# A change to a kernel

A Trainium2 kernel in raw Bass. Each change is traced through the code before it is run; then its result is given, and at the end why.

## The inputs

From the reference program:

~~~python
kernel_name = 'mk_cond_resid_d2_seqx_r4_2a4fdc'
~~~

The reference program's inputs, by name, type and shape:

~~~text
x: float32 [2, 1024, 256]
itok_B_0_2: int32 [2]
itok_B_0_15: int32 [2]
L0_cond_expert_wi: float32 [4, 256, 1024]
L0_cond_expert_wo: float32 [4, 1024, 256]
L0_cond_share_wi: float32 [3, 256, 1024]
L0_cond_share_wo: float32 [3, 1024, 256]
L0_cond_gate_vecs: float32 [3, 4]
L0_cond_gate_w1: float32 [1024, 256]
L0_cond_gate_w2: float32 [256, 4]
L1_cond_fc1_w: float32 [1024, 256]
L1_cond_fc1_b: float32 [1024]
L1_cond_fc2_w: float32 [192, 1024]
L1_cond_fc2_b: float32 [192]
L1_cond_experts_w: float32 [16, 64, 1024]
L1_cond_experts_b: float32 [16, 64]
~~~

## The kernel

This version passes the check below. Parts that the changes do not touch are left out, as marked.

~~~python
import concourse.bass as bass
from concourse import mybir
from contextlib import ExitStack
def residual_moe_program(nc, x, itok_gate, itok_part, expert_wi, expert_wo, share_wi, share_wo, gate_vecs,
                         gate_w1, gate_w2, fc1_w, fc1_b, fc2_w, fc2_b, experts_w, experts_b, out):
    f32 = mybir.dt.float32
    f32r = mybir.dt.float32r
    i32 = mybir.dt.int32
    ALU = mybir.AluOpType
    ACT = mybir.ActivationFunctionType
    AX = mybir.AxisListType
    P = 128
    B, S, D = x.shape
    F = share_wi.shape[2]
    SHARED = fc2_w.shape[0]
    NSH = share_wi.shape[0]
    NE = expert_wi.shape[0]
    NPART = experts_w.shape[0]
    T = 512
    TB = S // T
    DK = D // P
    NF = F // P
    J = NF // 2
    SHARPNESS = 10.0
    REST = SHARED - P
    Q = 32
    NQ = P // Q
# ... lines 28 to 31 left out
    NP = len(PASSES)
    NS = J * NP
# ... lines 34 to 39 left out
    W_A11, W_A22, W_A12, W_S1, W_S2, W_S3, W_S4 = range(7)
    X_B11, X_B21, X_B22, X_T1, X_T2, X_T3, X_T4 = range(7)
    PRODUCTS = {"P1": (W_A11, X_B11, 0, True, False), "P2": (W_A12, X_B21, 0, False, True),
                "P6": (W_S2, X_T2, 1, True, True), "P7": (W_S3, X_T3, 1, True, False),
                "P4": (W_A22, X_T4, 1, False, True), "P5": (W_S1, X_T1, 2, True, False),
                "P3": (W_S4, X_B22, 2, False, True)}
    ORDER = ["P1", "P6", "P2", "P7", "P5", "P4", "P3"]
    BLOCK = {"11": (1, 0), "12": (1, 1), "21": (0, 0), "22": (0, 1)}
    USED = ["11", "21", "22", "12"]
    SUMS = ["U2", "U3", "22", "21", "12"]
# ... lines 50 to 58 stand in the diff
    def made_of(s):
        return ["11", "22", "21", "12"] if s else USED
    def up_count(s, name):
        return 4 + len(ORDER) * (s - 1) + ORDER.index(name) + 1 if s else 1 + USED.index(name)
    def sum_count(s, name):
        return len(SUMS) * (s - 1) + SUMS.index(name) + 1
    def made_count(s, blk):
        return 4 * s + made_of(s).index(blk) + 1
    def low_count(s, blk):
        return made_count(s, blk) - max(0, s - POOL_LOW)
# ... lines 69 to 77 left out
    with ctx:
        def sb(name, shape, dt=f32):
            return ctx.enter_context(nc.sbuf_tensor(name, shape, dt))
        def sem(name):
            return ctx.enter_context(nc.semaphore(name))
# ... lines 83 to 88 left out
        x_hi = sb("x_hi", [P, B, 7, T], f32r)
        x_lo = sb("x_lo", [P, B, 7, T], f32r)
        x_raw = sb("x_raw", [P, T])
# ... lines 92 to 126 left out
        held = nc.dram_tensor("held_share", [NSH, B, TB, P, DK * T], f32, kind="Internal").ap()
        held_x = nc.dram_tensor("held_x", [B, TB * DK, P, T], f32, kind="Internal").ap()
# ... lines 129 to 142 left out
        T_HOME = [one, one, [x_raw[:, :]] + one[:3], two]
# ... lines 144 to 147 left out
        def x_of(q, op):
            b11, b21, _, b22 = x_home(q)
            t1, t2, t3, t4 = T_HOME[q]
            return {X_B11: b11, X_B21: b21, X_B22: b22, X_T1: t1, X_T2: t2, X_T3: t3, X_T4: t4}[op]
# ... lines 152 to 156 left out
        out_ps = [[bank(f"out_ps{t}{k}") for k in range(DK)] for t in range(TB)]
# ... lines 158 to 173 left out
        x_kept = sem("x_kept")
        x_out = [sem(f"x_out{b}") for b in range(B)]
        zeros_made = sem("zeros_made")
        ident_made = sem("ident_made")
        x_turned = sem("x_turned")
        x_back = sem("x_back")
        raw_kept = sem("raw_kept")
        t_made = [sem(f"t_made{q}") for q in range(4)]
        xhi_done = [sem(f"xhi_done{q}") for q in range(4)]
        x_ready = [sem(f"x_ready{q}") for q in range(4)]
# ... lines 184 to 190 stand in the diff
        wu_hi_done = sem("wu_hi_done")
        wu_ready = sem("wu_ready")
        wd_hi_done = sem("wd_hi_done")
        wd_ready = sem("wd_ready")
        rows_hi_done = sem("rows_hi_done")
        rows_ready = sem("rows_ready")
        up_done = sem("up_done")
        p1_saved = sem("p1_saved")
        sum_done = sem("sum_done")
        gelu_done = sem("gelu_done")
# ... lines 201 to 236 left out
        def _(sp):
# ... lines 238 to 255 left out
            def load_x(t):
                src = x[1, t * T:(t + 1) * T, :].rearrange("(j i) (k q c) -> i j k q c", i=Q, k=DK, q=NQ)
                for k in range(DK):
                    for q in range(NQ):
                        dst = mix[q * Q:(q + 1) * Q, TB + t, k, :].rearrange("i (j c) -> i j c", c=Q)
                        sp.dma_start(dst, src[:, :, k, q, :]).then_inc(x_blocks[t], 16)
# ... lines 262 to 293 left out
            def load_raw(j):
# ... lines 295 to 298 left out
                up = back[:, 0, :].rearrange("p (k n c) -> p k n c", k=DK, c=Q)
# ... lines 300 to 302 left out
                for q in range(NQ):
                    part = slice(q * Q, (q + 1) * Q)
                    if j == J:
                        src = experts_w[bass.ds(e_idx[1], 1), :, :]\
                            .rearrange("a (d i) (f q c) -> i (a d) f q c", i=Q, q=NQ, c=Q)
                        for d in range(DJ - SJ):
                            sp.dma_start(rows[part, :, d, :], src[:, d, :, q, :]).then_inc(raw_in[1], 16)
                        continue
                    for k in range(DK):
                        sp.dma_start(up[part, k, :, :], fc1_w[wide, k * P + q * Q:k * P + (q + 1) * Q]
# ... lines 313 to 338 left out
            def keep_x(b):
# ... lines 340 to 342 left out
                else:
                    sp.wait_ge(x_kept, 3)
                    for i, src in enumerate([back[:, 0, :], back[:, 1, :], x_raw[:, :], back[:, 2, :]]):
                        sp.dma_start(held_x[0, i], src).then_inc(x_out[0], 16)
            def load_back(b, o):
                block = MIX_ORDER[b][o]
                t, k = divmod(block, DK)
                if b == 0 and o == 0:
                    sp.wait_ge(held_out[0], 16 * 5)
                    sp.wait_ge(held_out[1], 16 * 5)
                    sp.wait_ge(x_out[1], 16)
                    sp.wait_ge(turned_out[1], 16 * (J + 1))
                elif b == 0 and o == 2:
                    sp.wait_ge(held_out[0], 16 * 6)
                    sp.wait_ge(held_out[1], 16 * 6)
                    sp.wait_ge(gate_sums[1], 6)
                elif b == 0:
                    sp.wait_ge(mix_step, 1 if o == 1 else 2)
                elif o == 0:
                    sp.wait_ge(mix_step, 3)
                elif o == 1:
                    sp.wait_ge(wu_ready, set_count(L1_SET, 1))
                elif o == 2:
                    sp.wait_ge(x_ready_pool[2], 7)
                else:
                    sp.wait_ge(wu_ready, set_count(L1_SET, 3))
                for i in [2, 3, 0, 1]:
                    src = held[i, b, t, :, k * T:(k + 1) * T] if i < NSH else held_x[b, block]
                    sp.dma_start(MIX_HOME[b][o][i], src).then_inc(held_in[4 * b + o], 16)
# ... lines 372 to 384 left out
            for it in range(NS):
# ... lines 386 to 413 left out
                    load_raw(RAW_AT.index(it))
                if it == 28:
                    load_back(0, 0)
                if it == 30:
                    load_back(0, 1)
                if it == 32:
                    load_back(0, 3)
                if it == 33:
                    load_back(0, 2)
# ... lines 423 to 430 stand in the diff
                    load_back(1, 3)
                if j == J - 1 and PASSES[p][2] == "share":
                    hold(p, 0)
                if it in (46, 47):
                    for n in range(2):
                        store(0, 2 * (it - 46) + n)
            for n in range(4):
                store(1, n)
            sp.wait_ge(out_stored, 16 * 4 * B)
        @block.gpsimd
        def _(pool):
            def weight_sums(m, j):
# ... lines 443 to 446 left out
                pool.tensor_tensor(s3, a11, a21, ALU.subtract).then_inc(w_sums, 1)
                pool.wait_ge(w_sums, before + 1)
                pool.tensor_tensor(s2, s1, a11, ALU.subtract).then_inc(w_sums, 1)
                pool.wait_ge(w_sums, before + 3)
                pool.tensor_tensor(s4, a12, s2, ALU.subtract).then_inc(w_sums, 1)
            def up_low(m, j):
                pool.wait_ge(wu_hi_done, set_count(m, j))
                pool.tensor_tensor(wu_lo[:, j, :, :], stage_up[:, j, 1:8, :], wu_hi[:, j, :, :].bitcast(f32),
                                   ALU.subtract).then_inc(wu_ready, 1)
            def down_low(m, j):
                fs = slice(2 * j, 2 * j + 2)
                pool.wait_ge(wd_hi_done, dn_count(m, j))
                pool.tensor_tensor(wd_lo[:, fs, :], stage_dn[:, fs, :], wd_hi[:, fs, :].bitcast(f32),
                                   ALU.subtract).then_inc(wd_ready, 1)
            def rows_low(j):
                fs = slice(2 * j, 2 * j + 2)
                pool.wait_ge(rows_hi_done, j + 1)
                pool.tensor_tensor(wd_lo[:, fs, SHARED:D], rows_v[:, fs, :], wd_hi[:, fs, SHARED:D].bitcast(f32),
                                   ALU.subtract).then_inc(rows_ready, 1)
            def x_sum(q, op):
                b11, b21, b12, b22 = x_home(q)
                t1, t2, t3, t4 = T_HOME[q]
                if q == 1:
                    pool.wait_ge(x_back, 4)
                elif op == X_T1:
                    pool.wait_ge(mix_step, max(mixed(q, 0), mixed(q, 2)))
                    if q == 2:
                        pool.wait_ge(x_out[0], 16 * 4)
                elif op == X_T4:
                    pool.wait_ge(mix_step, mixed(q, 1))
                else:
                    pool.wait_ge(mix_step, max(mixed(q, 2), mixed(q, 3)))
                    if q == 2:
                        pool.wait_ge(mix_step, 4)
                if op in (X_T2, X_T4):
                    pool.wait_ge(t_made[q], 1 if op == X_T2 else 2)
                dst, a, b = {X_T1: (t1, b12, b11), X_T2: (t2, b22, t1), X_T3: (t3, b22, b12), X_T4: (t4, b21, t2)}[op]
                pool.tensor_tensor(dst, a, b, ALU.subtract).then_inc(t_made[q], 1)
            def x_low(q, op):
                pool.wait_ge(xhi_done[q], X_MADE[q].index(op) + 1)
                pool.tensor_tensor(x_lo[:, X_BATCH[q], op, :], x_of(q, op), x_hi[:, X_BATCH[q], op, :].bitcast(f32),
                                   ALU.subtract).then_inc(x_ready_pool[q], 1)
            def x_as_whole():
                pool.wait_ge(x_ready_pool[1], len(LOW_POOL[1]))
                pool.wait_ge(x_ready[1], len(LOW_DVE[1]))
                for n, op in enumerate([X_B11, X_B21, X_B22]):
                    pool.tensor_tensor(back[:, n, :], x_hi[:, 0, op, :].bitcast(f32), x_lo[:, 0, op, :].bitcast(f32),
                                       ALU.add).then_inc(x_kept, 1)
            def mixture(b, o):
                _, _, third, whole = MIX_HOME[b][o]
                pool.wait_ge(third_done, 4 * b + o + (0 if b else 1))
                pool.tensor_tensor(third, third, whole, ALU.add).then_inc(part_done, 1)
            def last_low(s):
                n = ring(s, "12")
                pool.wait_ge(hi_done, made_count(s, "12"))
                pool.tensor_tensor(hid_lo[:, n, :], c12[:, :], hid_hi[:, n, :].bitcast(f32), ALU.subtract)\
                    .then_inc(hid_pool, 1)
            pool.memset(zeros[:, :], 0.0).then_inc(zeros_made, 1)
            pool.memset(ones[:, :], 1.0).then_inc(ident_made, 1)
            pool.memset(ident[:, :], 0.0).then_inc(ident_made, 1)
            pool.wait_ge(ident_made, 2)
# ... lines 508 to 516 stand in the diff
                weight_sums(0, j)
# ... lines 518 to 529 stand in the diff
                    rows_low(ROWS_SPLIT[it])
                if it == 1:
                    for op in (X_T1, X_T2, X_T3, X_T4):
                        x_sum(1, op)
                if it == 2:
                    for op in LOW_POOL[1]:
                        x_low(1, op)
                if it == 6:
                    x_as_whole()
                if it in MIX:
                    mixture(0, MIX[it])
                if it == 30:
                    x_low(2, X_B11)
                if it == 32:
                    x_low(2, X_B21)
                if it == 34:
# ... lines 546 to 564 stand in the diff
                    for op in (X_T2, X_T3):
                        x_sum(3, op)
                    x_low(3, X_B22)
                    x_sum(3, X_T4)
                    x_low(3, X_T4)
        @block.tensor
        def _(pe):
            def product(ps, hi_w, lo_w, hi_m, lo_m, start, stop):
                pe.matmul(ps, hi_w, hi_m, start=start, stop=False, skip_group_check=True)
                pe.matmul(ps, hi_w, lo_m, start=False, stop=False, skip_group_check=True)
                return pe.matmul(ps, lo_w, hi_m, start=False, stop=stop, skip_group_check=True)
            def wait_x(q, op):
                if op in LOW_DVE[q]:
                    pe.wait_ge(x_ready[q], LOW_DVE[q].index(op) + 1)
                elif op in LOW_POOL[q]:
                    pe.wait_ge(x_ready_pool[q], LOW_POOL[q].index(op) + 1)
            def first(blk):
                c, t = BLOCK[blk]
                ps = [up_ps[0], up_ps[1], up_ps[2], aux_ps][USED.index(blk)]
                for k in range(DK):
                    w = 2 * k + c
                    b, op = [[(0, X_B11), (0, X_B21)], [(1, 0), (0, X_B22)]][t][k]
                    if blk == "11" and k == 0:
                        pe.wait_ge(first_w, 1)
# ... lines 589 to 598 stand in the diff
            def up(s, name):
                if s >= NS:
                    return
                p, j = divmod(s, J)
                m, b, _, _ = PASSES[p]
                w, op, n, start, stop = PRODUCTS[name]
                if name == "P1":
                    if p == FIRST_PASS[m] or p == 1 and j == 0:
                        pe.wait_ge(wu_ready, set_count(m, j))
                    pe.wait_ge(hid_ready, low_count(s - 1, "11"))
                if name == "P6":
                    if s == 1:
                        pe.wait_ge(hid_ready, low_count(0, "21"))
                    else:
                        pe.wait_ge(sum_done, sum_count(s - 1, "21"))
                if name == "P5":
                    if s == 1:
                        pe.wait_ge(hid_ready, low_count(0, "22"))
                    else:
                        pe.wait_ge(sum_done, sum_count(s - 1, "12"))
                if name == "P2":
                    pe.wait_ge(p1_saved, s)
                if name == "P7":
                    pe.wait_ge(sum_done, sum_count(s, "U2"))
                if name == "P4":
                    pe.wait_ge(sum_done, sum_count(s, "U3"))
                if name == "P3":
                    pe.wait_ge(sum_done, sum_count(s, "22"))
                if s in X_STEP:
                    wait_x(X_STEP.index(s), op)
                product(up_ps[n][:, :], wu_hi[:, j, w, :], wu_lo[:, j, w, :], x_hi[:, b, op, :], x_lo[:, b, op, :],
                        start, stop).then_inc(up_done, 1)
            def down(s, blk, k):
                if s < 0:
                    return
                p, j = divmod(s, J)
                m = PASSES[p][0]
                c, t = BLOCK[blk]
                f = 2 * j + c
                if k == 0:
                    if blk == "11":
                        if p == FIRST_PASS[m]:
                            pe.wait_ge(wd_ready, dn_count(m, j))
                        if p == ROWS_PASS:
                            pe.wait_ge(rows_ready, j + 1)
                    if blk == "12" and s >= POOL_LOW:
                        pe.wait_ge(hid_pool, s - POOL_LOW + 1)
                    else:
                        pe.wait_ge(hid_ready, low_count(s, blk))
                    if j == 0 and p and blk in ("11", "22"):
                        pe.wait_ge(out_taken[t], evacuated(t, p - 1))
                if s == 0:
                    pe.wait_ge(t_made[0], 4 if (blk, k) == ("11", 1) else 3)
                cols = slice(k * P, (k + 1) * P)
                n = ring(s, blk)
                start = j == 0 and blk in ("11", "22")
                stop = j == J - 1 and blk in ("21", "12")
                mm = product(out_ps[t][k][:, :], wd_hi[:, f, cols], wd_lo[:, f, cols], hid_hi[:, n, :],
# ... lines 657 to 662 stand in the diff
                        pe.wait_ge(x_loaded[2 * t + j // 2], 16)
                    mm = pe.transpose(out_ps[t][k][:, j * P:(j + 1) * P], nat_x[:, t, j, k * P:(k + 1) * P],
                                      ident[:, :])
                mm.then_inc(x_turned, 1)
            def turn_y(b, n):
                t, k = divmod(n, DK)
                pe.wait_ge(out_taken[t], evacuated(t, L1_PASS + b))
                if b or n:
                    pe.wait_ge(y_rows, 4 * b + n)
                else:
# ... lines 673 to 696 left out
            pe.wait_ge(zeros_made, 1)
            warm(6)
            pe.wait_ge(ident_made, 3)
            for k in range(DK):
                turn_x(0, k)
            for k in range(DK):
                turn_x(1, k)
            warm(2)
            first("11")
            first("21")
# ... lines 707 to 712 stand in the diff
                down(it, "11", 0)
                up(it + 1, "P6")
                down(it, "11", 1)
                up(it + 1, "P2")
                down(it, "21", 0)
                up(it + 1, "P7")
                if it == 28:
                    gate_first(0)
                down(it, "21", 1)
                if it == 45:
# ... lines 723 to 725 left out
                up(it + 1, "P5")
                down(it, "22", 0)
                up(it + 1, "P4")
                if it == 28:
                    gate_second(0)
                down(it, "22", 1)
                up(it + 1, "P3")
# ... lines 733 to 738 left out
                down(it, "12", 0)
                if it == NS - 1:
                    turn_y(1, 0)
                down(it, "12", 1)
# ... lines 743 to 745 left out
        def _(act):
# ... lines 747 to 753 left out
            def save_p1(s):
                act.wait_ge(up_done, up_count(s, "P1"))
# ... lines 756 to 759 left out
                act.copy(p1_copy[:, :], up_ps[0][:, :]).then_inc(p1_saved, 1)
            def high(s, blk):
                c, _ = BLOCK[blk]
                f = 2 * (s % J) + c
                if s == 0:
                    act.wait_ge(up_done, up_count(0, blk))
                    src = [up_ps[0], up_ps[1], up_ps[2], aux_ps][USED.index(blk)][:, :]
                elif blk == "11":
                    act.wait_ge(up_done, up_count(s, "P2"))
                    src = up_ps[0][:, :]
                else:
                    act.wait_ge(sum_done, sum_count(s, blk))
                    src = {"22": c22, "21": c21, "12": c12}[blk][:, :]
                if s >= L1_STEP:
                    g = s - L1_STEP
                    if blk == "11":
                        act.wait_ge(sum_done, sum_count(s, "U2"))
                        dst = p1_copy[:, :]
                    else:
                        dst = src
                    if g == 0 and blk == "11":
                        act.wait_ge(bias_loaded, 16 * (1 + 3 * B))
                    act.activation(dst, src, ACT.Gelu, bias=b1[:, f:f + 1]).then_inc(gelu_done, 1)
                    act.wait_ge(gelu_done, 4 * g + made_of(s).index(blk) + 1)
                    src = dst
# ... lines 785 to 787 left out
                dst = hid_hi[:, ring(s, blk), :]
                if s < L1_STEP:
                    act.activation(dst, src, ACT.Relu).then_inc(hi_done, 1)
                else:
                    act.copy(dst, src).then_inc(hi_done, 1)
            def up_high(m, j):
# ... lines 794 to 796 left out
                if m:
                    act.wait_ge(up_done, up_count(J * (FIRST_PASS[m] - 1) + j, "P3"))
                act.copy(wu_hi[:, j, :, :], stage_up[:, j, 1:8, :]).then_inc(wu_hi_done, 1)
            def down_high(m, j):
# ... lines 801 to 804 left out
                act.copy(wd_hi[:, fs, :], stage_dn[:, fs, :]).then_inc(wd_hi_done, 1)
            def rows_high(j):
# ... lines 807 to 810 left out
                act.copy(wd_hi[:, fs, SHARED:D], rows_v[:, fs, :]).then_inc(rows_hi_done, 1)
            def x_highs(q, *ops):
                for op in ops:
                    if op in (X_T1, X_T2, X_T3, X_T4):
                        act.wait_ge(t_made[q], 1 + [X_T1, X_T2, X_T3, X_T4].index(op))
                    elif q == 1:
                        act.wait_ge(x_back, 4)
                        act.wait_ge(up_done, 4)
                    else:
                        act.wait_ge(mix_step, mixed(q, {X_B11: 0, X_B21: 1, X_B22: 3}[op]))
                    act.copy(x_hi[:, X_BATCH[q], op, :], x_of(q, op)).then_inc(xhi_done[q], 1)
# ... lines 822 to 826 left out
            def take_out(p, t):
                _, b, kind, i = PASSES[p]
                s = J * p + J - 1
                act.wait_ge(down_done, used_count(s, "21" if t == 0 else "12"))
                if kind == "share":
                    if p:
                        act.wait_ge(held_out[t], 16 * (2 * i + b))
                    else:
                        act.wait_ge(x_ready[1], len(LOW_DVE[1]))
                        act.wait_ge(x_ready_pool[1], len(LOW_POOL[1]))
                        act.wait_ge(x_out[1], 16)
                    for c in range(B):
                        if t == 0 and p > GATE_PASSES[c][0]:
                            act.wait_ge(gate_sums[c], DK * sum(g < p for g in GATE_PASSES[c]))
                    for k in range(DK):
                        op = act.copy(spill[:, DK * t + k, :], out_ps[t][k][:, :])
                else:
                    if t == 0:
                        act.wait_ge(pair_step, 5 * B)
                    for k in range(DK):
                        op = act.activation(mix[:, TB * b + t, k, :], out_ps[t][k][:, :], ACT.Copy,
                                            scale=pair_w[:, b, 0:1])
                op.then_inc(out_taken[t], 1)
            def y_copy(b, n):
                t, k = divmod(n, DK)
                if b == 0 and n == 0:
                    act.wait_ge(wu_ready, set_count(L1_SET, J - 1))
                    act.wait_ge(x_ready[3], len(LOW_DVE[3]))
                    act.wait_ge(x_ready_pool[3], len(LOW_POOL[3]))
                    act.wait_ge(mix_step, 4 * B)
                act.wait_ge(y_turned, 4 * b + n + 1)
                act.copy(nat_y[:, TB * b + t, :, k * P:(k + 1) * P],
                         aux_ps[:, :].rearrange("p (j c) -> p j c", c=P)).then_inc(y_rows, 1)
            def exp_of_logits(b):
                act.wait_ge(gate_step, GATE_STEPS * b + 2)
                act.activation(gate_exp[:, b, :], aux_ps[:, 0:4], ACT.Exp, bias=gate_bias[:, b:b + 1])\
                    .then_inc(gate_exp_done, 1)
            def gate_relu(b):
                act.wait_ge(gate_up, b + 1)
                act.activation(gate_hid[:, :, :].rearrange("p k n -> p (k n)"), aux_ps[:, 0:DK * P], ACT.Relu)\
                    .then_inc(gate_hid_done, 1)
# ... lines 868 to 875 stand in the diff
            act.copy(wu_hi[:, J - 1, 0:4, :], stage_up[:, 0, 0:4, :]).then_inc(first_hi, 1)
            first_high(1)
            act.wait_ge(x_turned, 3)
            act.copy(x_raw[:, :], out_ps[1][0][:, :]).then_inc(raw_kept, 1)
            first_high(2)
            first_high(3)
            up_high(0, 1)
            down_high(0, 0)
            high(0, "11")
            x_highs(0, X_T1, X_T2)
            high(0, "21")
            x_highs(0, X_T3, X_T4)
            high(0, "22")
            for it in range(NS):
                p, j = divmod(it, J)
                s = it + 1
                if s < NS:
                    save_p1(s)
                if it == 40:
                    exp_of_logits(1)
                high(it, "12")
                if it == 41:
                    x_highs(3, X_B11)
                if it == 42:
                    x_highs(3, X_T1)
                if it == 43:
                    x_highs(3, X_B21, X_T4)
                if j == 0 and p and PASSES[p - 1][2] in ("share", "first"):
                    take_out(p - 1, 1)
                if it in UP_SPLIT:
                    up_high(*UP_SPLIT[it])
                if s < NS:
                    high(s, "11")
                if it == 2:
                    act.wait_ge(pair_step, 2 * B)
                    for b in range(B):
                        act.activation(pair_exp[:, b, :], gv[:, b, :], ACT.Exp, scale=SHARPNESS,
                                       bias=pair_bias[:, b:b + 1]).then_inc(pair_exp_done, 1)
                if it in DN_SPLIT:
                    down_high(*DN_SPLIT[it])
                if it in ROWS_SPLIT:
                    rows_high(ROWS_SPLIT[it])
                if it == 2:
                    x_highs(1, X_T2, X_T1)
                if it == 28:
# ... lines 921 to 928 stand in the diff
                    take_out(p, 0)
                if s < NS:
                    high(s, "22")
                if it in (45, 46):
                    y_copy(0, 2 * (it - 45))
                if s < NS:
                    high(s, "21")
                if it == 1:
                    x_highs(1, X_B11, X_B21, X_B22)
                if it == 2:
                    x_highs(1, X_T3, X_T4)
                if it == 28:
                    exp_of_logits(0)
                if it == 30:
                    x_highs(2, X_B11)
                if it == 32:
# ... lines 945 to 952 stand in the diff
                    third(1, 1)
                if it == 41:
                    third(1, 3)
                if it == 42:
                    x_highs(3, X_B22, X_T2, X_T3)
                if it in (45, 46):
                    y_copy(0, 2 * (it - 45) + 1)
            for n in range(4):
                y_copy(1, n)
        @block.vector
        def _(dve):
            def total(s, name):
                if name == "U2":
                    dve.wait_ge(p1_saved, s)
                    dve.wait_ge(up_done, up_count(s, "P6"))
# ... lines 968 to 970 left out
                elif name == "U3":
                    dve.wait_ge(up_done, up_count(s, "P7"))
                    dve.wait_ge(sum_done, sum_count(s, "U2"))
                    out_, ps, other = u3, up_ps[1], u2
                elif name == "22":
                    dve.wait_ge(up_done, up_count(s, "P5"))
                    dve.wait_ge(sum_done, sum_count(s, "U3"))
                    out_, ps, other = c22, up_ps[2], u3
                elif name == "21":
                    dve.wait_ge(up_done, up_count(s, "P4"))
                    out_, ps, other = c21, up_ps[1], u2
                else:
                    dve.wait_ge(up_done, up_count(s, "P3"))
# ... lines 984 to 987 left out
            def low(s, blk):
# ... lines 989 to 991 left out
                if s < L1_STEP:
                    src = {"11": up_ps[0], "22": c22, "21": c21, "12": c12}[blk]
                    if s == 0:
                        src = [up_ps[0], up_ps[1], up_ps[2], aux_ps][USED.index(blk)]
                    dve.scalar_tensor_tensor(out=hid_lo[:, n, :], in0=src[:, :], scalar=0.0, in1=hi, op0=ALU.max,
                                             op1=ALU.subtract).then_inc(hid_ready, 1)
                else:
                    src = {"11": p1_copy, "22": c22, "21": c21, "12": c12}[blk]
                    dve.tensor_tensor(hid_lo[:, n, :], src[:, :], hi, ALU.subtract).then_inc(hid_ready, 1)
            def take_out(p, t):
                _, b, kind, _ = PASSES[p]
                s = J * p + J - 1
                dve.wait_ge(down_done, used_count(s, "21" if t == 0 else "12"))
                if kind == "last" and b == 0 and t == 0:
                    dve.wait_ge(bias_loaded, 16 * (1 + 3 * B))
                for k in range(DK):
                    dst = mix[:, TB * b + t, k, :]
                    if kind == "second":
                        if k == 0:
                            dve.wait_ge(out_taken[t], evacuated(t, p - 1))
                        op = dve.scalar_tensor_tensor(out=dst, in0=out_ps[t][k][:, :], scalar=pair_w[:, b, 1:2],
                                                      in1=dst, op0=ALU.mult, op1=ALU.add)
                    else:
                        op = dve.scalar_tensor_tensor(out=dst, in0=out_ps[t][k][:, :], scalar=b2[:, b, k:k + 1],
                                                      in1=dst, op0=ALU.add, op1=ALU.add)
                op.then_inc(out_taken[t], 1)
# ... lines 1018 to 1034 left out
            def token():
# ... lines 1036 to 1039 left out
                for k in range(DK):
                    dve.scalar_tensor_tensor(out=gate_token[:, k:k + 1], in0=out_ps[0][k][:, 0:1],
# ... lines 1042 to 1082 left out
            def mixture(b, o, *steps):
                t, k = divmod(MIX_ORDER[b][o], DK)
                at = mix[:, TB * b + t, k, :]
                s0, s1, s2, whole = MIX_HOME[b][o]
                n = 4 * b + o
                for step in steps:
                    if step == 0:
                        dve.wait_ge(gate_step, GATE_STEPS * (b + 1))
                        dve.wait_ge(held_in[n], 16 * 4)
                        dve.scalar_tensor_tensor(out=s2, in0=s2, scalar=gate[:, b, 3:4], in1=whole, op0=ALU.mult,
                                                 op1=ALU.add).then_inc(mix_part, 1)
                    elif step == 1:
                        if (b, o) == (1, 0):
                            dve.wait_ge(mix_part, 2 * n + 1)
                        else:
                            dve.wait_ge(part_done, n + 1 - b)
                        if t == 1:
                            dve.wait_ge(out_taken[1], evacuated(1, GATE_PASSES[b][-1] if b else 5))
                        dve.scalar_tensor_tensor(out=at, in0=at, scalar=gate[:, b, 0:1], in1=s2, op0=ALU.mult,
                                                 op1=ALU.add).then_inc(mix_part, 1)
                    elif step == 2:
                        dve.wait_ge(mix_part, 2 * n + 1 + b)
                        dve.scalar_tensor_tensor(out=at, in0=s0, scalar=gate[:, b, 1:2], in1=at, op0=ALU.mult,
                                                 op1=ALU.add).then_inc(mix_part, 1)
                    else:
                        dve.wait_ge(mix_part, 2 * n + 2 + b)
                        dve.scalar_tensor_tensor(out=at, in0=s1, scalar=gate[:, b, 2:3], in1=at, op0=ALU.mult,
                                                 op1=ALU.add).then_inc(mix_step, 1)
            def x_lows(q, *ops):
                for op in ops:
                    dve.wait_ge(xhi_done[q], X_MADE[q].index(op) + 1)
                    dve.tensor_tensor(x_lo[:, X_BATCH[q], op, :], x_of(q, op), x_hi[:, X_BATCH[q], op, :].bitcast(f32),
# ... lines 1115 to 1124 stand in the diff
                    dve.wait_ge(raw_kept, 1)
                    dve.tensor_tensor(t1, x_raw[:, :], out_ps[0][0][:, :], ALU.subtract).then_inc(t_made[0], 1)
                elif op == X_T2:
                    dve.wait_ge(t_made[0], 1)
                    dve.tensor_tensor(t2, out_ps[1][1][:, :], t1, ALU.subtract).then_inc(t_made[0], 1)
                elif op == X_T3:
                    dve.tensor_tensor(t3, out_ps[1][1][:, :], x_raw[:, :], ALU.subtract).then_inc(t_made[0], 1)
                else:
                    dve.wait_ge(t_made[0], 2)
                    dve.tensor_tensor(t4, out_ps[0][1][:, :], t2, ALU.subtract).then_inc(t_made[0], 1)
# ... lines 1135 to 1141 left out
                    dve.wait_ge(turned_out[1], 16 * j)
                if j < J:
                    dve.wait_ge(raw_in[0], 16 * NQ * DK * (j + 1))
                    dve.transpose(back[:, 2, :], back[:, 0, :]).then_inc(turned, 1)
                    dve.wait_ge(raw_in[1], 16 * NQ * 4 * (j + 1))
                else:
                    dve.wait_ge(raw_in[1], 16 * NQ * (4 * J + DJ - SJ))
                dve.transpose(back[:, 3, :], back[:, 1, :]).then_inc(turned, 1)
            first_low(0)
            dve.wait_ge(first_hi, 1)
# ... lines 1152 to 1157 stand in the diff
            first_sum(X_T3)
            first_sum(X_T4)
            low(0, "11")
            x_lows(0, X_T1, X_T2)
            low(0, "21")
            x_lows(0, X_T3, X_T4)
            low(0, "22")
            for it in range(NS):
                p, j = divmod(it, J)
                s = it + 1
                if j == 0 and p - 1 in (5, 10):
                    take_out(p - 1, 1)
                if it == 40:
                    gate_maximum(1)
                if s < NS:
# ... lines 1173 to 1182 stand in the diff
                    low(s, "11")
                if it == 1:
                    pair_bias_steps()
                if it == 3:
                    pair_weight_steps()
                if it == 41:
                    mixture(1, 1, 1, 2)
                if it == 42:
                    mixture(1, 2, 3)
                    mixture(1, 3, 1)
                if s < NS:
                    total(s, "U3")
                    if s >= L1_STEP:
                        low(s, "11")
                    total(s, "22")
                if it == 39:
                    token()
# ... lines 1200 to 1205 stand in the diff
                if s < NS:
                    total(s, "12")
                if it == 28:
                    gate_maximum(0)
                if s < NS:
                    low(s, "21")
                if it == 28:
                    gate_softmax(0)
                if j == 0 and p - 1 in GATE_PASSES[0] + GATE_PASSES[1] and p - 1 not in (6, 9):
                    gate_terms(p - 1)
                if it == 0:
                    for t in range(TB):
                        for k in range(DK):
                            x_back_turn(t, k)
                if it == 1:
                    x_lows(1, X_B11, X_B21, X_B22)
                if it == 2:
                    x_lows(1, X_T2, X_T1)
# ... lines 1224 to 1235 stand in the diff
            take_out(NP - 1, 1)
_INS = ['x', 'itok_B_0_2', 'itok_B_0_15', 'L0_cond_expert_wi', 'L0_cond_expert_wo', 'L0_cond_share_wi',
        'L0_cond_share_wo', 'L0_cond_gate_vecs', 'L0_cond_gate_w1', 'L0_cond_gate_w2', 'L1_cond_fc1_w',
        'L1_cond_fc1_b', 'L1_cond_fc2_w', 'L1_cond_fc2_b', 'L1_cond_experts_w', 'L1_cond_experts_b']
def kernel(**inputs):
    import numpy as _np
    import concourse.bacc as _bacc
    from concourse import mybir as _mybir
    from concourse.bass_utils import run_bass_kernel_spmd as _run
    nc = _bacc.Bacc("TRN2", target_bir_lowering=False, num_devices=1)
# ... lines 1246 to 1255 left out
~~~

## The check

Each version is built for the chip and then run in the instruction-level simulator with its race detector on. The run must end, and the outputs must be finite and agree with the reference within bounds. A version can fail by a data race, a semaphore race, a deadlock, NaN or inf, wrong values, a read of memory that it has not written, or a refusal by the build. The simulator fills memory that was never written with NaN and refuses most reads of bytes that still belong to an earlier tile.

## Change 1, to the kernel above

~~~diff
--- before.py
+++ after.py
@@ -50,9 +50,9 @@
     RING = 5
     X_BATCH = [0, 1, 0, 1]
     X_MADE = [[X_T1, X_T2, X_T3, X_T4], [X_B11, X_B21, X_B22, X_T2, X_T1, X_T3, X_T4],
-              [X_B11, X_B21, X_T1, X_T2, X_T3, X_T4, X_B22], [X_B11, X_T1, X_B22, X_T2, X_T3, X_B21, X_T4]]
+              [X_B11, X_B21, X_T1, X_B22, X_T2, X_T3, X_T4], [X_B11, X_T1, X_B22, X_T2, X_T3, X_B21, X_T4]]
     LOW_DVE = [[X_T1, X_T2, X_T3, X_T4], [X_B11, X_B21, X_B22, X_T2, X_T1], [], [X_T2, X_T3, X_B21]]
-    LOW_POOL = [[], [X_T3, X_T4], [X_B11, X_B21, X_T1, X_T2, X_T3, X_T4, X_B22],
+    LOW_POOL = [[], [X_T3, X_T4], [X_B11, X_B21, X_T1, X_B22, X_T2, X_T3, X_T4],
                 [X_B11, X_T1, X_B22, X_T4]]
     X_STEP = [1, J, L1_STEP, L1_STEP + J]
     POOL_LOW = L1_STEP + 1
@@ -184,7 +184,6 @@
         x_ready_pool = [sem(f"x_ready_pool{q}") for q in range(4)]
         first_x_hi = sem("first_x_hi")
         first_x = sem("first_x")
-        first_x_pool = sem("first_x_pool")
         w_sums = sem("w_sums")
         first_hi = sem("first_hi")
         first_w = sem("first_w")
@@ -423,8 +422,8 @@
                 if it == 35:
                     load_back(1, 0)
                 if it == 39:
+                    load_back(1, 1)
                     load_back(1, 2)
-                    load_back(1, 1)
                 if it == 40:
                     load_rows()
                 if it == 41:
@@ -508,9 +507,6 @@
             pool.affine_select(out=ident[:, :], in_=ident[:, :], compare_op=ALU.not_equal, fill=1.0, base=0,
                                pattern=[[-1, P]], channel_multiplier=1).then_inc(ident_made, 1)
             weight_sums(0, 1)
-            pool.wait_ge(first_x_hi, 3)
-            pool.tensor_tensor(x_lo[:, 1, 0, :], x_raw[:, :], x_hi[:, 1, 0, :].bitcast(f32), ALU.subtract)\
-                .then_inc(first_x_pool, 1)
             up_low(0, 1)
             down_low(0, 0)
             for j in (2, 3, 0):
@@ -518,12 +514,12 @@
             for it in range(NS):
                 if it >= POOL_LOW:
                     last_low(it)
-                if it == 42:
-                    mixture(1, 3)
                 if it in UP_SPLIT:
                     if UP_SPLIT[it][0]:
                         weight_sums(*UP_SPLIT[it])
                     up_low(*UP_SPLIT[it])
+                if it == 39:
+                    x_low(2, X_T4)
                 if it in DN_SPLIT:
                     down_low(*DN_SPLIT[it])
                 if it in ROWS_SPLIT:
@@ -546,19 +542,20 @@
                     x_sum(2, X_T1)
                     x_low(2, X_T1)
                 if it == 36:
-                    for op in (X_T2, X_T3, X_T4):
-                        x_sum(2, op)
+                    x_sum(2, X_T2)
+                    x_low(2, X_B22)
                 if it == 37:
-                    for op in (X_T2, X_T3):
-                        x_low(2, op)
+                    x_sum(2, X_T3)
+                    x_low(2, X_T2)
                 if it == 38:
-                    for op in (X_T4, X_B22):
-                        x_low(2, op)
+                    x_sum(2, X_T4)
+                    x_low(2, X_T3)
                 if it == 40:
                     mixture(1, 1)
                 if it == 41:
                     x_low(3, X_B11)
                     mixture(1, 2)
+                    mixture(1, 3)
                     x_sum(3, X_T1)
                 if it == 42:
                     x_low(3, X_T1)
@@ -589,10 +586,7 @@
                     if blk == "11":
                         pe.wait_ge(first_x, k + 1)
                     if blk == "22":
-                        if k == 0:
-                            pe.wait_ge(first_x_pool, 1)
-                        else:
-                            pe.wait_ge(first_x, 3)
+                        pe.wait_ge(first_x, 3 + k)
                     mm = product(ps[:, :], wu_hi[:, J - 1, w, :], wu_lo[:, J - 1, w, :], x_hi[:, b, op, :],
                                  x_lo[:, b, op, :], k == 0, k == DK - 1)
                 mm.then_inc(up_done, 1)
@@ -657,6 +651,22 @@
                              hid_lo[:, n, :], start, stop)
                 if k == DK - 1:
                     mm.then_inc(down_done, 1)
+            def last_operands(it):
+                down(it, "11", 0)
+                down(it, "11", 1)
+                up(it + 1, "P1")
+                down(it, "21", 0)
+                down(it, "21", 1)
+                up(it + 1, "P6")
+                down(it, "22", 0)
+                up(it + 1, "P2")
+                down(it, "22", 1)
+                up(it + 1, "P7")
+                up(it + 1, "P5")
+                down(it, "12", 0)
+                up(it + 1, "P4")
+                down(it, "12", 1)
+                up(it + 1, "P3")
             def turn_x(t, k):
                 for j in range(T // P):
                     if k == 0 and j % 2 == 0:
@@ -707,6 +717,9 @@
             first("22")
             first("12")
             for it in range(NS):
+                if it == X_STEP[3] - 1:
+                    last_operands(it)
+                    continue
                 up(it + 1, "P1")
                 if it == 40:
                     gate_second(1)
@@ -868,8 +881,8 @@
             def first_high(n):
                 t, k = divmod(n, DK)
                 act.wait_ge(x_turned, n + 1)
-                dst = x_hi[:, 1, 0, :] if n == 2 else x_hi[:, 0, [X_B11, X_B21, None, X_B22][n], :]
-                act.copy(dst, out_ps[t][k][:, :]).then_inc(first_x_hi, 1)
+                b, op = [(0, X_B11), (0, X_B21), (1, 0), (0, X_B22)][n]
+                act.copy(x_hi[:, b, op, :], out_ps[t][k][:, :]).then_inc(first_x_hi, 1)
             load_first()
             first_high(0)
             act.wait_ge(up_loaded[0], 32)
@@ -921,8 +934,14 @@
                     gate_relu(0)
                 if it in MIX:
                     third(0, MIX[it])
+                if it == 36:
+                    x_highs(2, X_B22)
                 if it == 37:
-                    x_highs(2, X_T2, X_T3)
+                    x_highs(2, X_T2)
+                if it == 38:
+                    x_highs(2, X_T3)
+                if it == 39:
+                    x_highs(2, X_T4)
                 if it == 41:
                     third(1, 2)
                 if j == J - 1 and PASSES[p][2] in ("share", "first"):
@@ -945,8 +964,6 @@
                     x_highs(2, X_B21)
                 if it == 34:
                     x_highs(2, X_T1)
-                if it == 37:
-                    x_highs(2, X_T4, X_B22)
                 if it == 39:
                     gate_relu(1)
                 if it == 40:
@@ -1115,10 +1132,11 @@
                                       ALU.subtract).then_inc(x_ready[q], 1)
             def first_low(n):
                 t, k = divmod(n, DK)
-                op = [X_B11, X_B21, None, X_B22][n]
+                b, op = [(0, X_B11), (0, X_B21), (1, 0), (0, X_B22)][n]
                 dve.wait_ge(first_x_hi, n + 1)
-                dve.tensor_tensor(x_lo[:, 0, op, :], out_ps[t][k][:, :], x_hi[:, 0, op, :].bitcast(f32),
-                                  ALU.subtract).then_inc(first_x, 1)
+                src = x_raw[:, :] if n == 2 else out_ps[t][k][:, :]
+                dve.tensor_tensor(x_lo[:, b, op, :], src, x_hi[:, b, op, :].bitcast(f32), ALU.subtract)\
+                    .then_inc(first_x, 1)
             def first_sum(op):
                 t1, t2, t3, t4 = T_HOME[0]
                 if op == X_T1:
@@ -1152,6 +1170,7 @@
             dve.tensor_tensor(wu_lo[:, J - 1, 0:4, :], stage_up[:, 0, 0:4, :], wu_hi[:, J - 1, 0:4, :].bitcast(f32),
                               ALU.subtract).then_inc(first_w, 1)
             first_low(1)
+            first_low(2)
             first_low(3)
             first_sum(X_T1)
             first_sum(X_T2)
@@ -1173,10 +1192,10 @@
                     total(s, "U2")
                 if it == 40:
                     gate_softmax(1)
+                if it == 40:
+                    take_out(9, 1)
                 if it < POOL_LOW:
                     low(it, "12")
-                if it == 40:
-                    take_out(9, 1)
                 if it == 28:
                     gate_terms(6)
                 if s < L1_STEP:
@@ -1200,6 +1219,13 @@
                     gate_terms(9)
                 if s < NS:
                     total(s, "21")
+                if it == 40:
+                    mixture(1, 0, 0)
+                if it == 41:
+                    mixture(1, 1, 3)
+                if it == 42:
+                    mixture(1, 3, 2)
+                if s < NS:
                     low(s, "22")
                 if j == J - 1 and PASSES[p][2] in ("second", "last"):
                     take_out(p, 0)
@@ -1224,12 +1250,11 @@
                 if it in MIX:
                     mixture(0, MIX[it], 1, 2, 3)
                 if it == 40:
-                    mixture(1, 0, 0, 1, 2, 3)
+                    mixture(1, 0, 1, 2, 3)
                 if it == 41:
-                    mixture(1, 1, 3)
                     mixture(1, 2, 1, 2)
                 if it == 42:
-                    mixture(1, 3, 2, 3)
+                    mixture(1, 3, 3)
                     x_lows(3, X_T2, X_T3, X_B21)
                 if it in TURN_AT:
                     turn(TURN_AT.index(it))
~~~

### Trace

1. Hunks in diff order.
   - `X_MADE[2]` and `LOW_POOL[2]` move X_B22 from seventh to fourth.
   - `first_x_pool` is dropped.
   - SP issues `load_back(1, 1)` before `load_back(1, 2)` at it 39.
   - Pool loses its x_lo[:,1,0] subtraction, takes `x_low(2, X_T4)` at it 39, spreads the q=2 sums and lows over its 36 to 38, and runs `mixture(1, 3)` at it 41.
   - PE: `first("22")` waits on `first_x`. `last_operands` replaces the loop body at it 43.
   - ACT: `first_high` is rewritten. The q=2 highs go to its 36 to 39.
   - DVE: `first_low(2)` is new. `take_out(9, 1)` precedes `low(40, "12")`. Some mixture steps move before `low(s, "22")`.

2. Startup. `first_low(0..3)` raises `first_x` to 1, 2, 3, 4. `first("11")` waits for 1 and 2. `first("22")` waits `3 + k`, so 3 and 4. "21" and "12" follow them in PE order and reuse the same operands. Does `first_low(2)` read x_raw before it is written? ACT issues `act.copy(x_raw...)` and then `first_high(2)`, which makes the third `first_x_hi` increment. The Trainium skill's PSUM page calls the ScalarE queue strict FIFO, and the wait for 3 comes from the instruction after the x_raw copy. x_lo[:,1,0] is next written by `x_lows(1, X_B11...)`, whose `xhi_done[1]` follows ACT's wait for `up_done` 4, so the PE reads are over. The order holds.

3. Removing Pool's `wait_ge(first_x_hi, 3)`: the next Pool work is `up_low(0, 1)`, which waits on `wu_hi_done`. Neither it nor `down_low` reads x_hi or x_raw. Pool's later write of x_raw, X_T1 of q=2, waits for `x_out[0]` 64 and mix_step, far behind DVE's startup reads. Nothing depended on the removed wait.

4. Counts for q=2. ACT order is B11 (30), B21 (32), T1 (34), B22 (36), T2 (37), T3 (38), T4 (39), which equals `X_MADE[2]`. Pool lows run B11, B21, T1, B22 (36), T2 (37), T3 (38), T4 (39), which equals `LOW_POOL[2]`. Pool sums are T1 (34), T2 (36), T3 (37), T4 (38), so `t_made[2]` is 1, 2, 3, 4, as ACT expects. PE waits for T4 at 7 and B22 at 4. All indices agree.

5. Can step 40's operands deadlock? Since it 28, 40, 46 and 47 and the pass numbers fit J=4 and NS=48, L1_STEP is 40. At it 39 PE runs P1, P6, P2, P7, P5, P4. P4 needs Pool's T4 low, which needs ACT's T4 high at it 39. That high sits after `high(40, "11")`, which needs only P2(40) and U2(40), and before `high(40, "22")`. P4 is not needed to reach it. T3's low is a whole iteration earlier. Pool's `up_low` ahead of T4 needs ACT's `up_high`, which stands before `high(40, "11")`. No cycle appears.

6. ACT at it 36: `x_highs(2, X_B22)` waits `mixed(2, 3)` before `high(37, "22")`. Could DVE's fourth mixture come at the end of it 36? Then DVE would sit in `low(37, "22")` waiting for ACT, a cycle. The keys of MIX are left out. The before-version has ACT waiting for T2 in the middle of it 37, so the mixture is at 36 or earlier. The data of (0,3) is requested at it 32, and (1,0) waits mix_step 3 at it 35. Printed lines do not show key 36, so this stays open but unproven.

7. SP swap. (1,1) waits `wu_ready` for set (L1,1), and (1,2) waits `x_ready_pool[2]` 7. Did (1,1) lean on the other's wait? Its own wait names stage set 1 and (1,3)'s names set 3, which matches homes in staging memory; MIX_HOME is left out. For (1,2), the seventh low is now T4; Pool FIFO issue puts the others before it, and all seven increments must have completed, so every T home has been read.

8. Mixture counts. After batch 0 `mix_part` is 8. For n=4, steps 0, 1, 2 give 9, 10, 11, and the waits are 9, 10, 11. For n=5, steps 1, 2 give 12, 13; step 3 waits `2*5+2+1` = 13. For n=6: 14, 15, with step 3 waiting for 15. For n=7: step 1 gives 16, step 2 waits 16 and gives 17, step 3 waits 17. mix_step still runs 5, 6, 7, 8. Splitting the calls around `low` preserves every value.

9. Pool `mixture(1, 3)` at it 41 waits `third_done` 7, from ACT `third(1, 3)` late in it 41. Does ACT need later Pool work first? It needs `high(42, "22")` and `high(42, "21")`, hence PE through P4(42). PE's down(41,"12") needs `hid_pool` 1, given by `last_low(41)` at the head of Pool's it 41. `held_in[7]` needs set (L1,3), which the unchanged ACT position already required before it 42. X_T1's sum then follows, and ACT asks for it only at it 42. It closes.

10. `last_operands(43)`. Ups are P1, P6, P2, P7, P5, P4, P3, equal to ORDER; downs finish 11, 21, 22, 12, as in the loop, so `up_done` and `down_done` counts hold. Does P1(44), now behind down(43,"11"), close a cycle with ACT? ACT at 43 does `save_p1(44)`, then the B21 and T4 highs, for which DVE waits at the end of it 42. down(43,"11") needs low(43,"11"), earlier in DVE's it 42, and `wd_ready` for j=3. If that split were at ACT's it 43 it would follow `high(44, "11")`, which needs P2(44), behind down(43,"11") in the old order too; so it lies earlier. P1 then releases ACT.

11. Rest of that body: down(43,"21") and ("22") use lows of it 42. down(43,"12") needs `last_low(43)`, whose Pool predecessor x_low(3,X_T4) is freed by ACT after P1. P7 and P5 need U2(44) and sum "12"(43), P4 needs U3(44), P3 needs "22"(44), which needs P5. Reuse of five hid slots by step 44 reaches back to (42,"12"), (43,"11"), (43,"22"), (43,"21"), all consumed without needing P3(44). Skipped branches are for other values of it, among them 28, 40 and 45. Some omitted branches cannot be checked.

12. `take_out(9, 1)` before `low(40, "12")`: it waits for down(39,"12"), fed by low(39,"12") in the preceding iteration. `mixture(1, 0, 0)` at it 40 waits for the gate made just before on DVE and for held_in[4], asked for at it 35. Both close.

13. Weighing: no printed line gives a certain fault. The riskiest new access is DVE's read of x_raw in `first_low(2)`, closed by `dve.wait_ge(first_x_hi, n + 1)`. The residual risk is a deadlock from the hidden MIX keys, or an overlap of homes. The forecast is a pass.

Verdict before the run: it passes the check (chance of passing: 80 in 100).

### Result

The version passed the check.

## Why change 1 passed

A near version failed with a data race:

~~~text
PsumBankConflict: PSUM bank conflict (core 0): Activation READ(out_ps10) and the earlier DVE READ(out_ps10) both use PSUM bank 5, partitions 0-31, and nothing orders them: the earlier instruction is DVE instruction #4 and engine Activation is only synchronized with DVE instructions through #0.
Prior Instruction I-5404 : DVE TensorTensor wait:S[first_x_hi]>=3 out=[dt.float32r@x_lo_set+3584:[[7168, 128], [1, 512]]] in=[dt.float32@out_ps10_set:[[512, 128], [1, 512]], dt.float32@x_hi_set+3584:[[7168, 128], [1, 512]]] op=AluOpType.subtract  update:S[first_x]++1
[cut]
~~~

From that version to this one:

~~~diff
--- before.py
+++ after.py
@@ -515,10 +515,10 @@
                 if it >= POOL_LOW:
                     last_low(it)
-                if it == 39:
-                    x_low(2, X_T4)
                 if it in UP_SPLIT:
                     if UP_SPLIT[it][0]:
                         weight_sums(*UP_SPLIT[it])
                     up_low(*UP_SPLIT[it])
+                if it == 39:
+                    x_low(2, X_T4)
                 if it in DN_SPLIT:
                     down_low(*DN_SPLIT[it])
@@ -889,7 +889,8 @@
             act.copy(wu_hi[:, J - 1, 0:4, :], stage_up[:, 0, 0:4, :]).then_inc(first_hi, 1)
             first_high(1)
+            act.wait_ge(x_turned, 3)
+            act.copy(x_raw[:, :], out_ps[1][0][:, :]).then_inc(raw_kept, 1)
             first_high(2)
             first_high(3)
-            act.copy(x_raw[:, :], out_ps[1][0][:, :]).then_inc(raw_kept, 1)
             up_high(0, 1)
             down_high(0, 0)
@@ -907,6 +908,4 @@
                     exp_of_logits(1)
                 high(it, "12")
-                if it == 39:
-                    x_highs(2, X_T4)
                 if it == 41:
                     x_highs(3, X_B11)
@@ -942,4 +941,6 @@
                 if it == 38:
                     x_highs(2, X_T3)
+                if it == 39:
+                    x_highs(2, X_T4)
                 if it == 41:
                     third(1, 2)
@@ -1134,6 +1135,7 @@
                 b, op = [(0, X_B11), (0, X_B21), (1, 0), (0, X_B22)][n]
                 dve.wait_ge(first_x_hi, n + 1)
-                dve.tensor_tensor(x_lo[:, b, op, :], out_ps[t][k][:, :], x_hi[:, b, op, :].bitcast(f32),
-                                  ALU.subtract).then_inc(first_x, 1)
+                src = x_raw[:, :] if n == 2 else out_ps[t][k][:, :]
+                dve.tensor_tensor(x_lo[:, b, op, :], src, x_hi[:, b, op, :].bitcast(f32), ALU.subtract)\
+                    .then_inc(first_x, 1)
             def first_sum(op):
                 t1, t2, t3, t4 = T_HOME[0]
~~~

The easiest place to break was the startup read for x_lo[:,1,0], which this change moves from Pool to DVE. Here `src = x_raw[:, :] if n == 2 else out_ps[t][k][:, :]` keeps DVE off out_ps[1][0]. At startup ACT alone reads that bank: first `act.copy(x_raw[:, :], out_ps[1][0][:, :])`, then `first_high(2)`. DVE's subtraction waits for `first_x_hi` 3, the increment of the copy that follows the x_raw copy on ACT's queue.

The near version read `out_ps[t][k]` for n == 2 and issued ACT's x_raw copy after `first_high(3)`. Its message shows I-5404, waiting for first_x_hi>=3 and reading out_ps10 in PSUM bank 5. An Activation read of the same bank was ordered after DVE only through #0. That read is likely the late x_raw copy; the printed part does not show it. Nothing makes that copy wait for first_low(2).

The rule comes from the message, and the Trainium skill's PSUM page agrees: two engines on one bank and quadrant collide even when both only read. The other low parts read banks that ACT has finished with: `first_high(3)` reads out_ps[1][1] and raises first_x_hi to 4 before `first_low(3)` reads it.

On a chip. No chip run of this version is shown, and a pass in the simulator leaves that open.

The trace in hindsight. The forecast was right. Step 2 decided it by ordering the x_raw copy before DVE's read. It never asked about the bank that the near version hit.

Step 10 is false in "the B21 and T4 highs, for which DVE waits at the end of it 42": `x_lows(3, X_T2, X_T3, X_B21)` waits for B21, sixth in `X_MADE[3]`; T4 belongs to Pool's `x_low(3, X_T4)`. Step 5 is too narrow in saying that `high(40, "11")` "needs only P2(40) and U2(40)": at step 40 it also waits for `bias_loaded`.

Steps 6, 7, 10 and 11 rested partly on left-out lines: the MIX keys, MIX_HOME, the split tables and the ring formula. The pass settles, for the simulator, the deadlock doubt of step 6 and the overlap doubt of step 7.

To carry over. When a startup subtraction moves from Pool to VectorE, check whether its source is the SBUF copy or the PSUM bank itself. If it is the bank, check that every ScalarE read of that bank is ordered against it, reads included.
